# A change to a kernel

A Trainium2 kernel in Tile for eight cores. Each change is traced through the code before it is run; then its result is given, and at the end why.

## The inputs

The reference program's inputs, by name, type and shape, before any split over the cores:

~~~text
x: bfloat16 [64, 32, 256]
ctx_512: bfloat16 [64, 257, 128]
L0_xattn_Wq: bfloat16 [256, 1024]
L0_xattn_Wk: bfloat16 [128, 1024]
L0_xattn_Wv: bfloat16 [128, 1024]
L0_xattn_Wo: bfloat16 [1024, 256]
L0_xattn_bo: bfloat16 [256]
L0_attn_Wq: bfloat16 [256, 256]
L0_attn_bq: bfloat16 [256]
L0_attn_Wk: bfloat16 [256, 256]
L0_attn_bk: bfloat16 [256]
L0_attn_Wv: bfloat16 [256, 256]
L0_attn_bv: bfloat16 [256]
L0_attn_Wo: bfloat16 [256, 256]
L0_attn_bo: bfloat16 [256]
L0_attn_nrope_freq: bfloat16 [1]
L0_ffn_Wr: bfloat16 [8, 256]
L0_ffn_br: bfloat16 [8]
L0_ffn_Wl1: bfloat16 [8, 256, 1024]
L0_ffn_bl1: bfloat16 [8, 1024]
L0_ffn_Wl2: bfloat16 [8, 512, 256]
L0_ffn_bl2: bfloat16 [8, 256]
L0_ffn_biases_N: bfloat16 [8]
~~~

## The kernel

This version passes the check below.

~~~python
import math
import concourse.bass as bass
from concourse import mybir
F32 = mybir.dt.float32
BF16 = mybir.dt.bfloat16
U32 = mybir.dt.uint32
I32 = mybir.dt.int32
AF = mybir.ActivationFunctionType
OP = mybir.AluOpType
AX = mybir.AxisListType
NB = 8
NQ = 32
NK = 257
KT = [(0, 86), (86, 86), (172, 85)]
H = 16
NE = 8
def input_shard_spec():
    s8 = ("core_a", "core_b", "hbm")
    return {"x": (s8, None, None), "ctx_512": (s8, None, None)}
def kernel(tc, ins, outs):
    nc = tc.nc
    x_d, ctx_d = ins["x"], ins["ctx_512"]
    out_d = outs[0]
    P = 128
    import contextlib
    with contextlib.ExitStack() as es:
        wp = es.enter_context(tc.tile_pool(name="wp", bufs=1))
        wk = es.enter_context(tc.tile_pool(name="wk", bufs=2))
        ps = es.enter_context(tc.tile_pool(name="ps", bufs=1, space=bass.MemoryType.PSUM))
        def psS(shape, dt=F32, name="psS"):
            return ps.tile(shape, dt, tag="S", bufs=3, name=name)
        def psT(shape, dt=F32, name="psT"):
            return ps.tile(shape, dt, tag="T", bufs=2, name=name)
        def psO(shape, dt=F32, name="psO"):
            return ps.tile(shape, dt, tag="O", bufs=1, name=name)
        def psM(shape, dt=F32, name="psM", c=0):
            return ps.tile(shape, dt, tag=f"M{c}", bufs=1, name=name)
        frq = wp.tile([P, 1], BF16, name="frq")
        x_sb = wp.tile([P, 2, 256], BF16, name="x_sb")
        wk_sb = wp.tile([P, 1024], BF16, name="wk_sb")
        wq_sb = wp.tile([P, 2, 1024], BF16, name="wq_sb")
        ctx_sb = wp.tile([P, NB, 3, 128], BF16, name="ctx_sb")
        wv_sb = wp.tile([P, 1024], BF16, name="wv_sb")
        wo_sb = wp.tile([P, 8, 256], BF16, name="wo_sb")
        w2_sb = wp.tile([P, 2, 768], BF16, name="w2_sb")
        wo2_sb = wp.tile([P, 2, 256], BF16, name="wo2_sb")
        def load_ctx(eng, kt, hf):
            k0, kn = KT[kt]
            eng.dma_start(out=ctx_sb[:kn, 4 * hf:4 * hf + 4, kt, :], in_=ctx_d[4 * hf:4 * hf + 4, k0:k0 + kn, :].rearrange("b p c -> p b c"))
        brow = wp.tile([1, 256 + 768 + 256], BF16, name="brow")
        rrow = wp.tile([1, 2, 2 * NE], BF16, name="rrow")
        nc.vector.memset(rrow[:], 0.0)
        wr_sb = wp.tile([NE, 256], BF16, name="wr_sb")
        bl1_sb = wp.tile([64, 128], BF16, name="bl1_sb")
        bl2_sb = wp.tile([NE, 256], BF16, name="bl2_sb")
        nc.sync.dma_start(out=x_sb[:], in_=x_d[:, :, :].rearrange("b q d -> (b q) d").rearrange("(h p) d -> p h d", p=P))
        nc.scalar.dma_start(out=frq[:], in_=ins["L0_attn_nrope_freq"][:].unsqueeze(0).to_broadcast([P, 1]))
        nc.sync.dma_start(out=wq_sb[:], in_=ins["L0_xattn_Wq"].rearrange("(k p) n -> p k n", p=P))
        nc.scalar.dma_start(out=wk_sb[:], in_=ins["L0_xattn_Wk"][:, :])
        for kt in range(3):
            load_ctx(nc.sync, kt, 0)
        for kt in range(3):
            load_ctx(nc.sync, kt, 1)
        nc.sync.dma_start(out=wv_sb[:], in_=ins["L0_xattn_Wv"][:, :])
        nc.sync.dma_start(out=wo_sb[:], in_=ins["L0_xattn_Wo"].rearrange("(k p) n -> p k n", p=P))
        nc.sync.dma_start(out=brow[:, 0:256], in_=ins["L0_xattn_bo"][:].unsqueeze(0))
        for i, n in enumerate(["Wq", "Wk", "Wv"]):
            nc.sync.dma_start(out=w2_sb[:, :, i * 256:(i + 1) * 256], in_=ins["L0_attn_" + n].rearrange("(k p) n -> p k n", p=P))
        for off, n in [(256, "L0_attn_bq"), (512, "L0_attn_bk"), (768, "L0_attn_bv"), (1024, "L0_attn_bo")]:
            nc.sync.dma_start(out=brow[:, off:off + 256], in_=ins[n][:].unsqueeze(0))
        nc.sync.dma_start(out=wo2_sb[:], in_=ins["L0_attn_Wo"].rearrange("(k p) n -> p k n", p=P))
        nc.sync.dma_start(out=wr_sb[:], in_=ins["L0_ffn_Wr"][:, :])
        nc.sync.dma_start(out=bl1_sb[:], in_=ins["L0_ffn_bl1"].rearrange("e (k p) -> (e k) p", p=P))
        nc.sync.dma_start(out=rrow[:, 1, NE:2 * NE], in_=ins["L0_ffn_biases_N"][:].unsqueeze(0))
        for a in range(2):
            nc.sync.dma_start(out=rrow[:, 0, a * NE:(a + 1) * NE], in_=ins["L0_ffn_br"][:].unsqueeze(0))
        nc.sync.dma_start(out=bl2_sb[:], in_=ins["L0_ffn_bl2"][:, :])
        wl1_sb, wl2_sb = [], []
        for e in range(NE):
            a = wp.tile([P, 2, 1024], BF16, name=f"wl1_{e}")
            nc.sync.dma_start(out=a[:], in_=ins["L0_ffn_Wl1"][e].rearrange("(k p) n -> p k n", p=P))
            wl1_sb.append(a)
            b = wp.tile([P, 4, 256], BF16, name=f"wl2_{e}")
            nc.sync.dma_start(out=b[:], in_=ins["L0_ffn_Wl2"][e].rearrange("(k p) n -> p k n", p=P))
            wl2_sb.append(b)
        nc.scalar.preload_act_table_set("silu_and_others")
        def make_ident(t, n):
            nc.gpsimd.memset(t, 0.0)
            nc.gpsimd.affine_select(out=t, in_=t, compare_op=OP.not_equal, fill=1.0, base=0, pattern=[[-1, n]], channel_multiplier=1)
        warm = wp.tile([P, 512], BF16, name="warm")
        nc.vector.memset(warm[:], 0.0)
        idb = wp.tile([P, P], BF16, name="idb")
        make_ident(idb[:], P)
        mhalf = wp.tile([P, 2], F32, name="mhalf")
        nc.gpsimd.memset(mhalf[:], -0.5)
        iota_p = wp.tile([P, 1], I32, name="iota_p")
        nc.gpsimd.iota(iota_p[:], pattern=[[0, 1]], base=0, channel_multiplier=1)
        io8i = wp.tile([P, 16], I32, name="io8i")
        nc.gpsimd.iota(io8i[:], pattern=[[1, 16]], base=0, channel_multiplier=0)
        ones_r = wp.tile([1, P], BF16, name="ones_r")
        nc.gpsimd.memset(ones_r[:], 1.0)
        idf = wp.tile([P, P], F32, name="idf")
        make_ident(idf[:], P)
        Pts = []
        for i in range(3):
            t = wp.tile([P, 4, NK + 1], BF16, name=f"Pt{i}")
            nc.gpsimd.memset(t[:, :, NK:NK + 1], 0.0)
            Pts.append(t)
        def layernorm(src, out_ap, tagp):
            st = wk.tile([P, 6], F32, tag=tagp + "st", name="st")
            nc.vector.bn_stats(out=st[:], in_=src)
            mv = wk.tile([P, 2], F32, tag=tagp + "mv", name="mv")
            nc.vector.bn_aggr(out=mv[:], in_=st[:])
            ve = wk.tile([P, 1], F32, tag=tagp + "ve", name="ve")
            nc.vector.tensor_scalar(out=ve[:], in0=mv[:, 1:2], scalar1=1e-5, scalar2=None, op0=OP.add)
            rs = wk.tile([P, 1], F32, tag=tagp + "rs", name="rs")
            nc.gpsimd.tensor_tensor(out=rs[:], in0=ve[:], in1=mhalf[:, 0:1], op=OP.pow)
            yield
            nc.vector.tensor_scalar(out=out_ap, in0=src, scalar1=mv[:, 0:1], scalar2=rs[:, 0:1], op0=OP.subtract, op1=OP.mult)
        def mm(out, lhsT, rhs, start=True, stop=True):
            nc.tensor.matmul(out, lhsT, rhs, start=start, stop=stop)
        ENG = mybir.EngineType
        xn1T = wp.tile([P, 2, 2, P], BF16, name="xn1T")
        wkT = wp.tile([P, 8, P], BF16, name="wkT")
        ctxT = wp.tile([P, NB, NK + 1], BF16, name="ctxT")
        qT = wp.tile([P, 2, 8, P], BF16, name="qT")
        QT = wp.tile([P, NB, H, NQ], BF16, name="QT")
        mv1 = wp.tile([P, 2, 2], F32, name="mv1")
        ve1 = wp.tile([P, 2], F32, name="ve1")
        rs1 = wp.tile([P, 2], F32, name="rs1")
        pos_i = wp.tile([P, 1], I32, name="pos_i")
        posf = wp.tile([P, 1], F32, name="posf")
        io16 = wp.tile([P, 16], F32, name="io16")
        nexp = wp.tile([P, 16], F32, name="nexp")
        base_t = wp.tile([P, 1], F32, name="base_t")
        base_b = wp.tile([P, 16], F32, name="base_b")
        ang = wp.tile([P, 16], F32, name="ang")
        acs = wp.tile([P, 16], F32, name="acs")
        sn = wp.tile([P, 16], F32, name="sn")
        cs = wp.tile([P, 16], F32, name="cs")
        ropeC = wp.tile([P, 2, 16], F32, name="ropeC")
        ropeS = wp.tile([P, 2, 16], F32, name="ropeS")
        mask4f = wp.tile([P, 4], F32, name="mask4f")
        mask4 = wp.tile([P, 4, NQ], BF16, name="mask4")
        def ctx_tr(b):
            pt = psT([P, 3, 86], BF16, name="ctxps")
            for kt, (k0, kn) in enumerate(KT):
                nc.tensor.transpose(pt[:, kt, :kn], ctx_sb[:kn, b, kt, :], idb[:kn, :kn])
            nc.vector.tensor_copy(out=ctxT[:, b, 0:NK], in_=pt[:].rearrange("p a b -> p (a b)")[:, 0:NK])
        def xn_tr(hf):
            xn = wk.tile([P, 256], BF16, tag="xn1", name="xn1")
            nc.vector.tensor_scalar(out=xn[:], in0=x_sb[:, hf, :], scalar1=mv1[:, hf, 0:1], scalar2=rs1[:, hf:hf + 1], op0=OP.subtract, op1=OP.mult)
            pt = psM([P, 2, P], BF16, name="xn1ps")
            for k in range(2):
                nc.tensor.transpose(pt[:, k, :], xn[:, k * P:(k + 1) * P], idb[:])
            nc.vector.tensor_copy(out=xn1T[:, :, hf, :], in_=pt[:])
        def q_proj(hf, g):
            pq = psS([P, 4, P], name="pq")
            for i in range(4):
                for k in range(2):
                    mm(pq[:, i, :], wq_sb[:, k, (4 * g + i) * P:(4 * g + i + 1) * P], xn1T[:, k, hf, :], k == 0, k == 1)
            (nc.scalar.copy if g == 0 else nc.vector.tensor_copy)(out=qT[:, hf, 4 * g:4 * g + 4, :], in_=pq[:])
        def qk_proj(hf, g, par):
            pq = psS([P, 4, P], name="pq2")
            for i in range(4):
                mm(pq[:, i, :], wkT[par * 64:(par + 1) * 64, 4 * g + i, :], qT[par * 64:(par + 1) * 64, hf, 4 * g + i, :])
            dst = QT[:, 4 * hf:4 * hf + 4].rearrange("p b (k two) q -> p two k b q", two=2)[:, par, 4 * g:4 * g + 4]
            src = pq[:].rearrange("p i (b q) -> p i b q", q=NQ)
            if par == 0 and (g, hf) != (0, 0):
                nc.scalar.mul(out=dst, in_=src, mul=0.125)
            else:
                nc.vector.tensor_scalar(out=dst, in0=src, scalar1=0.125, scalar2=None, op0=OP.mult)
        def startup():
            wps = psM([P, 512], name="wps")
            for i in range(8):
                mm(wps[:], warm[:, 0:P], warm[:])
            for hf in range(2):
                st = wk.tile([P, 6], F32, tag="st1", name="st1")
                nc.vector.bn_stats(out=st[:], in_=x_sb[:, hf, :])
                nc.vector.bn_aggr(out=mv1[:, hf, :], in_=st[:])
            nc.vector.tensor_scalar(out=ve1[:], in0=mv1[:, :, 1], scalar1=1e-5, scalar2=None, op0=OP.add)
            nc.gpsimd.tensor_tensor(out=rs1[:], in0=ve1[:], in1=mhalf[:], op=OP.pow)
            nc.scalar.activation(out=base_t[:], in_=frq[:], func=AF.Tanh, scale=0.5)
            nc.vector.tensor_copy(out=io16[:], in_=io8i[:])
            nc.vector.tensor_scalar(out=nexp[:], in0=io16[:], scalar1=-1.0 / 16.0, scalar2=None, op0=OP.mult)
            nc.vector.tensor_scalar(out=base_b[:], in0=base_t[:].to_broadcast([P, 16]), scalar1=1700.0, scalar2=10000.0, op0=OP.mult, op1=OP.add)
            nc.gpsimd.tensor_tensor(out=ang[:], in0=base_b[:], in1=nexp[:], op=OP.pow)
            nc.vector.tensor_scalar(out=pos_i[:], in0=iota_p[:], scalar1=31, scalar2=None, op0=OP.bitwise_and)
            nc.vector.tensor_scalar(out=posf[:], in0=pos_i[:], scalar1=2.0 * math.pi / 31.0, scalar2=None, op0=OP.mult)
            xn_tr(0)
            pt = psT([P, 8, P], BF16, name="wkps")
            for k in range(8):
                nc.tensor.transpose(pt[:, k, :], wk_sb[:, k * P:(k + 1) * P], idb[:])
            q_proj(0, 0)
            nc.vector.tensor_copy(out=wkT[:], in_=pt[:])
            nc.vector.tensor_scalar(out=ang[:], in0=ang[:], scalar1=posf[:, 0:1], scalar2=-math.pi, op0=OP.mult, op1=OP.add)
            PI_ = 3.1415925
            nc.vector.tensor_scalar(out=ang[:], in0=ang[:], scalar1=PI_, scalar2=-PI_, op0=OP.min, op1=OP.max)
            nc.vector.tensor_scalar(out=acs[:], in0=ang[:], scalar1=-1.0, scalar2=None, op0=OP.mult)
            nc.vector.tensor_tensor(out=acs[:], in0=acs[:], in1=ang[:], op=OP.min)
            nc.vector.tensor_scalar(out=acs[:], in0=acs[:], scalar1=math.pi / 2, scalar2=None, op0=OP.add)
            nc.scalar.activation(out=sn[:], in_=ang[:], func=AF.Sin)
            nc.scalar.activation(out=cs[:], in_=acs[:], func=AF.Sin)
            nc.scalar.preload_act_table_set("exp_and_others")
            q_proj(0, 1)
            qk_proj(0, 0, 0)
            qk_proj(0, 0, 1)
            ctx_tr(0)
            qk_proj(0, 1, 0)
            qk_proj(0, 1, 1)
            ctx_tr(1)
        def late_consts():
            for i in range(2):
                nc.vector.tensor_scalar(out=ropeC[:, i, :], in0=cs[:], scalar1=-1.0, scalar2=None, op0=OP.mult)
            nc.vector.tensor_copy(out=ropeS[:, 0, :], in_=sn[:])
            nc.vector.tensor_scalar(out=ropeS[:, 1, :], in0=sn[:], scalar1=-1.0, scalar2=None, op0=OP.mult)
            nc.vector.tensor_reduce(out=mask4f[:], in_=idf[:].rearrange("p (b k) -> p b k", k=32), axis=AX.X, op=OP.add)
            nc.gpsimd.tensor_copy(out=mask4[:], in_=mask4f[:].unsqueeze(2).to_broadcast([P, 4, NQ]))
        x3all = wp.tile([P, 2, 8, 256], BF16, name="x3all")
        wrT = wp.tile([P, 2, 2, NE], BF16, name="wrT")
        bl1T = wp.tile([P, 64], F32, name="bl1T")
        def prep_router():
            pt = psM([P, 2, NE], BF16, name="wrps")
            for k in range(2):
                nc.tensor.transpose(pt[:, k, :], wr_sb[:, k * P:(k + 1) * P], idb[:NE, :NE])
            nc.vector.tensor_copy(out=wrT[:], in_=pt[:].unsqueeze(2).to_broadcast([P, 2, 2, NE]))
            pt = psM([P, 64], BF16, name="blps")
            nc.tensor.transpose(pt[:], bl1_sb[:], idb[:64, :64])
            nc.vector.tensor_copy(out=bl1T[:], in_=pt[:])
        ao = [wp.tile([P, 8, P], BF16, name=f"ao{hf}") for hf in range(2)]
        st = {}
        last_exp, pe_exp = [None], [None]
        def stB(b, t):
            hf, bb = divmod(b, 4)
            Pt = Pts[b % 3]
            if t == 0:
                st[b] = (wk.tile([P, 4], F32, tag="nm", bufs=3, name="nm"), wk.tile([P, 4], F32, tag="sm", bufs=3, name="sm"), wk.tile([P, 4], F32, tag="rc", bufs=3, name="rc"))
            nm, sm, rc = st[b]
            s = psS([P, NK], name="s")
            mm(s[:], QT[:, b, 4 * t:4 * t + 4, :].rearrange("p h q -> p (h q)"), ctxT[:, b, 0:NK])
            nc.vector.tensor_reduce(out=nm[:, t:t + 1], in_=s[:], axis=AX.X, op=OP.max, negate=True)
            last_exp[0] = nc.scalar.activation(out=Pt[:, t, 0:NK], in_=s[:], func=AF.Exp, bias=nm[:, t:t + 1], accum_out=sm[:, t:t + 1])
        def stN(b, u, eng=None):
            Pt = Pts[b % 3]
            nm, sm, rc = st[b]
            t = 2 * u
            nc.vector.reciprocal(out=rc[:, t:t + 2], in_=sm[:, t:t + 2])
            if eng is None:
                nc.gpsimd.tensor_tensor(out=Pt[:, t:t + 2, 0:NK], in0=Pt[:, t:t + 2, 0:NK], in1=rc[:, t:t + 2].unsqueeze(2).to_broadcast([P, 2, NK]), op=OP.mult)
            else:
                for w in range(t, t + 2):
                    nc.vector.tensor_scalar(out=Pt[:, w, 0:NK], in0=Pt[:, w, 0:NK], scalar1=rc[:, w:w + 1], scalar2=None, op0=OP.mult)
        def stC(b, u):
            Pt = Pts[b % 3]
            if u == 0:
                st[b, "PT"] = wk.tile([P, 3, 512], BF16, tag="PT", bufs=2, name="PT")
            pt = psT([86, 3, 256], BF16, name="ptps")
            for t in range(2):
                for kt in range(3):
                    nc.tensor.transpose(pt[:, kt, t * P:(t + 1) * P], Pt[:, 2 * u + t, kt * 86:(kt + 1) * 86], idb[:])
            nc.vector.tensor_copy(out=st[b, "PT"][:86, :, u * 256:(u + 1) * 256], in_=pt[:])
        def stO(b):
            PT = st[b, "PT"]
            o = psO([P, H, NQ], name="o")
            for kt, (k0, kn) in enumerate(KT):
                mm(o[:].rearrange("p h q -> p (h q)"), ctx_sb[:kn, b, kt, :], PT[:kn, kt, :], kt == 0, kt == 2)
            OT = wk.tile([P, H, NQ], BF16, tag="OT", bufs=2, name="OT")
            nc.scalar.copy(out=OT[:], in_=o[:])
            st[b, "OT"] = OT
        def stD(b):
            hf, bb = divmod(b, 4)
            OT = st[b, "OT"]
            pv = psO([P, 8, NQ], name="pv")
            for par in range(2):
                for i in range(8):
                    h = 2 * i + par
                    mm(pv[par * 64:(par + 1) * 64, i, :], wv_sb[:, h * 64:(h + 1) * 64], OT[:, h, :])
            nc.scalar.copy(out=ao[hf][:, :, bb * NQ:(bb + 1) * NQ], in_=pv[:])
        def xattn_gen():
            for i in range(10):
                c = i - 1
                d = i - 2
                if i < 8:
                    stB(i, 0)
                if 0 <= c < 8:
                    stN(c, 1, 1 if c == 7 else None)
                if i < 8:
                    stB(i, 1)
                yield
                if d >= 0:
                    stO(d)
                    yield
                if i < 8:
                    stB(i, 2)
                if 0 <= c < 8:
                    stC(c, 0)
                    yield
                if i < 8:
                    stB(i, 3)
                    stN(i, 0)
                yield
                if d >= 0:
                    stD(d)
                    if d == 3:
                        yield "D3"
                if 0 <= c < 8:
                    stC(c, 1)
                if i + 2 < 8:
                    ctx_tr(i + 2)
                yield
            yield "D7"
        def xproj(hf):
            px = psM([P, 256], name="px", c=hf)
            mm(px[:], ones_r[:], brow[:, 0:256], True, False)
            for k in range(8):
                mm(px[:], ao[hf][:, k, :], wo_sb[:, k, :], False, k == 7)
            x1 = wk.tile([P, 256], F32, tag="x1", name="x1")
            nc.vector.tensor_tensor(out=x1[:], in0=px[:], in1=x_sb[:, hf, :], op=OP.add)
            return x1
        def selfattn(hf, x1):
            xn = wk.tile([P, 256], BF16, tag="xn2", name="xn2")
            yield from layernorm(x1[:], xn[:], "l2")
            yield
            pt = psM([P, 2, P], BF16, name="xn2ps", c=hf)
            for k in range(2):
                nc.tensor.transpose(pt[:, k, :], xn[:, k * P:(k + 1) * P], idb[:])
            xT = wk.tile([P, 2, P], BF16, tag="xn2T", name="xn2T")
            nc.scalar.copy(out=xT[:], in_=pt[:])
            yield
            pqk = psM([P, 8, 64], name="pqk", c=hf)
            pqkf = pqk[:].rearrange("p h d -> p (h d)")
            mm(pqkf, ones_r[:], brow[:, 256:768], True, False)
            for k in range(2):
                mm(pqkf, xT[:, k, :], w2_sb[:, k, 0:512], False, k == 1)
            pv = psM([P, 256], name="pv2", c=hf)
            mm(pv[:], ones_r[:], brow[:, 768:1024], True, False)
            for k in range(2):
                mm(pv[:], xT[:, k, :], w2_sb[:, k, 512:768], False, k == 1)
            v = wk.tile([P, 256], BF16, tag="v", name="v")
            nc.scalar.copy(out=v[:], in_=pv[:])
            qk = wk.tile([P, 8, 64], BF16, tag="qk", name="qk")
            nc.scalar.copy(out=qk[:, :, 0:32], in_=pqk[:, :, 0:32])
            t1 = wk.tile([P, 8, 2, 16], F32, tag="t1", name="t1")
            t2 = wk.tile([P, 8, 2, 16], F32, tag="t2", name="t2")
            sp = pqk[:, :, 32:64].rearrange("p h (t j) -> p h t j", t=2)
            nc.vector.tensor_tensor(out=t1[:], in0=sp, in1=ropeC[:].unsqueeze(1).to_broadcast([P, 8, 2, 16]), op=OP.mult)
            nc.vector.tensor_tensor(out=t2[:], in0=sp[:, :, ::-1, :], in1=ropeS[:].unsqueeze(1).to_broadcast([P, 8, 2, 16]), op=OP.mult)
            nc.vector.tensor_tensor(out=qk[:, :, 32:64].rearrange("p h (t j) -> p h t j", t=2), in0=t1[:], in1=t2[:], op=OP.add)
            yield
            pt = psM([64, 8, P], BF16, name="qkps", c=hf)
            for h in range(8):
                nc.tensor.transpose(pt[:, h, :], qk[:, h, :], idb[:])
            qkT = wk.tile([64, 8, P], BF16, tag="qkT", name="qkT")
            nc.vector.tensor_copy(out=qkT[:, 0:5], in_=pt[:, 0:5])
            nc.scalar.copy(out=qkT[:, 5:8], in_=pt[:, 5:8])
            yield
            sc = psM([P, 4, NQ], name="sc", c=hf)
            for b in range(4):
                for h in range(4):
                    mm(sc[b * 32:(b + 1) * 32, h, :], qkT[:, h, b * 32:(b + 1) * 32], qkT[:, 4 + h, b * 32:(b + 1) * 32])
            mx = wk.tile([P, 4], F32, tag="mx", name="mx")
            nc.vector.tensor_reduce(out=mx[:], in_=sc[:], axis=AX.X, op=OP.max)
            sd = wk.tile([P, 4, NQ], F32, tag="sd", name="sd")
            nc.vector.tensor_tensor(out=sd[:], in0=sc[:], in1=mx[:].unsqueeze(2).to_broadcast([P, 4, NQ]), op=OP.subtract)
            yield
            pe = wk.tile([P, 4, NQ], F32, tag="pe", name="pe")
            if hf == 0:
                pe_exp[0] = nc.scalar.activation(out=pe[:], in_=sd[:], func=AF.Exp, scale=0.125)
            else:
                tt = wk.tile([P, 4, NQ], F32, tag="tt", name="tt")
                nc.scalar.activation(out=tt[:], in_=sd[:], func=AF.Tanh, scale=0.0625)
                dn = wk.tile([P, 4, NQ], F32, tag="dn", name="dn")
                nc.vector.tensor_scalar(out=dn[:], in0=tt[:], scalar1=-1.0, scalar2=1.0, op0=OP.mult, op1=OP.add)
                nc.vector.reciprocal(out=dn[:], in_=dn[:])
                nc.vector.scalar_tensor_tensor(out=pe[:], in0=tt[:], scalar=1.0, in1=dn[:], op0=OP.add, op1=OP.mult)
            yield
            sm = wk.tile([P, 4], F32, tag="sm2", name="sm2")
            nc.vector.tensor_reduce(out=sm[:], in_=pe[:], axis=AX.X, op=OP.add)
            nc.vector.reciprocal(out=sm[:], in_=sm[:])
            at = wk.tile([P, 4, NQ], BF16, tag="at", name="at")
            nc.vector.tensor_tensor(out=at[:], in0=pe[:], in1=sm[:].unsqueeze(2).to_broadcast([P, 4, NQ]), op=OP.mult)
            aT = wk.tile([P, 4, NQ], BF16, tag="aT", name="aT")
            nc.vector.transpose(out=aT[:].rearrange("p h q -> p (h q)"), in_=at[:].rearrange("p h q -> p (h q)"))
            bd = wk.tile([P, 4, 4, NQ], BF16, tag="bd", name="bd")
            nc.vector.tensor_tensor(out=bd[:], in0=aT[:].unsqueeze(2).to_broadcast([P, 4, 4, NQ]), in1=mask4[:].unsqueeze(1).to_broadcast([P, 4, 4, NQ]), op=OP.mult)
            yield
            po = psM([P, 2, P], name="po", c=hf)
            for h in range(4):
                mm(po[(h % 2) * 64:(h % 2) * 64 + 64, h // 2, :], v[:, h * 64:(h + 1) * 64], bd[:, h].rearrange("p b q -> p (b q)"))
            ao = wk.tile([P, 2, P], BF16, tag="ao2", name="ao2")
            nc.scalar.copy(out=ao[:], in_=po[:])
            yield
            px = psM([P, 256], name="px2", c=hf)
            mm(px[:], ones_r[:], brow[:, 1024:1280], True, False)
            for k in range(2):
                mm(px[:], ao[:, k, :], wo2_sb[:, k, :], False, k == 1)
            x2 = wk.tile([P, 256], F32, tag="x2", name="x2")
            nc.vector.tensor_tensor(out=x2[:], in0=px[:], in1=x1[:], op=OP.add)
            return x2
        def router(hf, x2):
            xn = wk.tile([P, 256], F32, tag="xn3", name="xn3")
            yield from layernorm(x2[:], xn[:], "l3")
            yield
            pt = psM([P, 2, P], F32, name="xn3ps", c=hf)
            for k in range(2):
                nc.tensor.transpose(pt[:, k, :], xn[:, k * P:(k + 1) * P], idf[:])
            xTb = wk.tile([P, 2, P], BF16, tag="xn3Tb", name="xn3Tb")
            nc.scalar.copy(out=xTb[:], in_=pt[:])
            xTl = wk.tile([P, 2, P], BF16, tag="xn3Tl", name="xn3Tl")
            nc.vector.tensor_tensor(out=xTl[:], in0=pt[:], in1=xTb[:], op=OP.subtract)
            yield
            pr = psM([P, 2, NE], F32, name="prt", c=hf)
            prf = pr[:].rearrange("p a e -> p (a e)")
            mm(prf, ones_r[:], rrow[:, 0], True, False)
            mm(prf, ones_r[:], rrow[:, 1], False, False)
            for k in range(2):
                mm(prf, xTb[:, k, :], wrT[:, k].rearrange("p a e -> p (a e)"), False, False)
            for k in range(2):
                mm(prf, xTl[:, k, :], wrT[:, k].rearrange("p a e -> p (a e)"), False, k == 1)
            yield
            t8 = wk.tile([P, 8], F32, tag="t8", name="t8")
            nc.vector.max(out=t8[:], in_=pr[:, 1])
            i8 = wk.tile([P, 8], U32, tag="i8", name="i8")
            nc.vector.max_index(out=i8[:], in_max=t8[:], in_values=pr[:, 1])
            if8 = wk.tile([P, 8], F32, tag="if8", name="if8")
            nc.vector.tensor_copy(out=if8[:], in_=i8[:])
            m2 = wk.tile([P, NE], F32, tag="m2", name="m2")
            nc.vector.tensor_scalar(out=m2[:], in0=io16[:, 0:8], scalar1=if8[:, 1:2], scalar2=None, op0=OP.is_equal)
            df = wk.tile([P, NE], F32, tag="df", name="df")
            nc.vector.scalar_tensor_tensor(out=df[:], in0=io16[:, 0:8], scalar=if8[:, 0:1], in1=m2[:], op0=OP.is_equal, op1=OP.subtract)
            dsx = wk.tile([P, NE], F32, tag="dsx", name="dsx")
            ds = wk.tile([P, 1], F32, tag="ds", name="ds")
            nc.vector.scalar_tensor_tensor(out=dsx[:], in0=df[:], scalar=1.0, in1=pr[:, 0], op0=OP.mult, op1=OP.mult, accum_out=ds[:])
            yield
            th = wk.tile([P, 1], F32, tag="th", name="th")
            nc.scalar.activation(out=th[:], in_=ds[:], func=AF.Tanh, scale=0.5)
            yield
            sm = wk.tile([P, NE], F32, tag="sm3", name="sm3")
            nc.vector.scalar_tensor_tensor(out=sm[:], in0=m2[:], scalar=2.0, in1=df[:], op0=OP.mult, op1=OP.add)
            ew = wk.tile([P, NE], BF16, tag="ew", name="ew")
            nc.vector.scalar_tensor_tensor(out=ew[:], in0=df[:], scalar=th[:, 0:1], in1=sm[:], op0=OP.mult, op1=OP.add)
            yield
            G = wk.tile([P, NE, P], BF16, tag="G", name="G")
            for g in range(2):
                pg = psM([P, 4, P], name="pg", c=hf)
                for i in range(4):
                    mm(pg[:, i, :], ew[:, 4 * g + i:4 * g + i + 1].to_broadcast([P, P]), idb[:])
                nc.scalar.mul(out=G[:, 4 * g:4 * g + 4, :], in_=pg[:], mul=0.5)
            yield
            pw = psM([NE, P], BF16, name="pw", c=hf)
            nc.tensor.transpose(pw[:], ew[:], idb[:])
            ewT = wk.tile([NE, P], BF16, tag="ewT", name="ewT")
            nc.vector.tensor_scalar(out=ewT[:], in0=pw[:], scalar1=0.5, scalar2=None, op0=OP.mult)
            return xTb, G, ewT, x2
        def expert_gen(hf, xTb, G, ewT, x2):
            y = (psO if hf == 0 else psM)([P, 256], name="y")
            mm(y[:], ewT[:], bl2_sb[:], True, False)
            pend = []
            def ymm(e, u):
                for k in range(4):
                    mm(y[:], u[:, k, :], wl2_sb[e][:, k, :], False, e == NE - 1 and k == 3)
            for e in range(NE):
                pa = psS([P, 4, P], name="pa")
                sa = wk.tile([P, 4, P], BF16, tag="sa", bufs=3, name="sa")
                sg = wk.tile([P, 4, P], BF16, tag="sg", bufs=3, name="sg")
                u = wk.tile([P, 4, P], BF16, tag="u", bufs=3, name="u")
                pe_bias = False
                nsp = 2 if hf == 0 else 0
                def up(p, off):
                    if pe_bias:
                        c = e * 8 + off
                        mm(p[:].rearrange("p a b -> p (a b)"), bl1_sb[:], idb[:64, c:c + 4].unsqueeze(2).to_broadcast([64, 4, P]), True, False)
                    for i in range(4):
                        for k in range(2):
                            mm(p[:, i, :], wl1_sb[e][:, k, (off + i) * P:(off + i + 1) * P], xTb[:, k, :], k == 0 and not pe_bias, k == 1 and (i == 3 or not pe_bias))
                up(pa, 0)
                if pe_bias:
                    nc.scalar.activation(out=sa[:], in_=pa[:], func=AF.Silu)
                else:
                    for i in range(4):
                        nc.scalar.activation(out=sa[:, i, :], in_=pa[:, i, :], func=AF.Silu, bias=bl1T[:, e * 8 + i:e * 8 + i + 1])
                if hf == 1 and e == NE - 1:
                    nc.vector.tensor_tensor(out=sg[:], in0=sa[:], in1=G[:, e, :].unsqueeze(1).to_broadcast([P, 4, P]), op=OP.mult)
                else:
                    for g in range(2):
                        nc.gpsimd.tensor_tensor(out=sg[:, 2 * g:2 * g + 2], in0=sa[:, 2 * g:2 * g + 2], in1=G[:, e, :].unsqueeze(1).to_broadcast([P, 2, P]), op=OP.mult)
                yield
                pb = psT([P, 4, P], name="pb1")
                up(pb, 4)
                yield
                if len(pend) > 1:
                    ymm(*pend.pop(0))
                if pe_bias:
                    nc.vector.tensor_tensor(out=u[:], in0=pb[:], in1=sg[:], op=OP.mult)
                else:
                    if nsp:
                        bs = wk.tile([P, 2, P], BF16, tag="bs", bufs=3, name="bs")
                        for i in range(nsp):
                            nc.scalar.activation(out=bs[:, i, :], in_=pb[:, i, :], func=AF.Identity, bias=bl1T[:, e * 8 + 4 + i:e * 8 + 5 + i])
                        nc.vector.tensor_tensor(out=u[:, 0:nsp, :], in0=bs[:], in1=sg[:, 0:nsp, :], op=OP.mult)
                    for i in range(nsp, 4):
                        nc.vector.scalar_tensor_tensor(out=u[:, i, :], in0=pb[:, i, :], scalar=bl1T[:, e * 8 + 4 + i:e * 8 + 5 + i], in1=sg[:, i, :], op0=OP.add, op1=OP.mult)
                pend.append((e, u))
                yield
            while pend:
                ymm(*pend.pop(0))
            nc.vector.tensor_tensor(out=x3[hf][:], in0=y[:], in1=x2[:], op=OP.add)
            yield
        x3 = [wp.tile([P, 256], BF16, name=f"x3_{hf}") for hf in range(2)]
        def gather(hf):
            with tc.collective(replica_groups=[list(range(8))], shared_outs=[x3all[:, hf]], sems=1) as cc:
                (recv,) = cc.sems
                cc.remote_dma_broadcast_einops(x3all[:, hf], x3[hf][:], remote_sem=recv, repeat="R p f -> S p R f")
                cc.wait_inc(recv, 16, acquire=[x3all[:, hf]])
            ov = out_d[:, :, :].rearrange("b q d -> (b q) d").rearrange("(r h p) d -> h p r d", h=2, p=P)
            nc.sync.dma_start(out=ov[hf], in_=x3all[:, hf])
        res = {}
        def chain_gen(hf):
            x1 = xproj(hf)
            yield
            x2 = yield from selfattn(hf, x1)
            yield
            res[hf] = yield from router(hf, x2)
        def prep_gen():
            xn_tr(1)
            yield
            for g in range(2):
                q_proj(1, g)
                yield
            for g in range(2):
                for par in range(2):
                    qk_proj(1, g, par)
                    yield
            late_consts()
            yield
            prep_router()
        def merge(main, sides, ratio, until=None):
            cnt = 0
            for tag in main:
                cnt += 1
                if tag is not None:
                    if tag == until:
                        return
                if cnt % ratio == 0 and sides:
                    if next(sides[0], "end") == "end":
                        sides.pop(0)
        def drain(sides):
            while sides:
                for g in list(sides):
                    if next(g, "end") == "end":
                        sides.remove(g)
        with tc.manual_schedule(engines={ENG.PE, ENG.DVE, ENG.Activation, ENG.Pool}):
            startup()
        if True:
            xg = xattn_gen()
            next(xg)
            next(xg)
            sides = [prep_gen()]
            merge(xg, sides, 1, "D3")
            sides.append(chain_gen(0))
            drain(sides)
            sides = []
            merge(xg, sides, 1, "D7")
            c1 = chain_gen(1)
            while 0 not in res:
                pass
            with tc.issue_after(pe_exp[0].ins), tc.issue_after(last_exp[0].ins):
                nc.scalar.preload_act_table_set("silu_and_others")
            drain([c1])
            wp2 = psS([P, 512], name="wp2")
            for i in range(26):
                mm(wp2[:, 0:256].rearrange("p (a b) -> p a b", a=8), warm[:, 0:P], ao[1][:, :, 64:96])
            merge(expert_gen(0, *res[0]), [], 2)
            merge(expert_gen(1, *res[1]), [], 2)
        gather(0)
        gather(1)
~~~

## The check

Each version is built for the chip and then run in the instruction-level simulator with its race detector on. The run must end, and the outputs must be finite and agree with the reference within bounds. A version can fail by a data race, a semaphore race, a deadlock, NaN or inf, wrong values, a read of memory that it has not written, or a refusal by the build. The simulator fills memory that was never written with NaN and refuses most reads of bytes that still belong to an earlier tile. Tile gives a tile its slot at its first write; tiles of one tag take their slots in the order in which the code first writes them, while other ready work may be reordered; a deadlock over slots is found when the kernel is built.

## Change 1, to the kernel above

~~~diff
--- before.py
+++ after.py
@@ -566,11 +566,15 @@
                 pass
             with tc.issue_after(pe_exp[0].ins), tc.issue_after(last_exp[0].ins):
                 nc.scalar.preload_act_table_set("silu_and_others")
-            drain([c1])
+            for _ in range(4):
+                next(c1)
             wp2 = psS([P, 512], name="wp2")
             for i in range(26):
                 mm(wp2[:, 0:256].rearrange("p (a b) -> p a b", a=8), warm[:, 0:P], ao[1][:, :, 64:96])
-            merge(expert_gen(0, *res[0]), [], 2)
+            with tc.manual_schedule(engines={ENG.PE, ENG.DVE, ENG.Activation}):
+                s1 = [c1]
+                merge(expert_gen(0, *res[0]), s1, 1)
+                drain(s1)
             merge(expert_gen(1, *res[1]), [], 2)
         gather(0)
         gather(1)
~~~

### Trace

1. The diff, in order.
   - `drain([c1])` becomes four `next(c1)` calls. These touch tag M1, the `wk` tags of the chain, and ACT, PE and DVE work of half 1.
   - `wp2` and its 26 matmuls are unchanged and use tag S. They now follow only part of the chain.
   - A `tc.manual_schedule` block over PE, DVE and Activation (not Pool) encloses `merge(expert_gen(0, ...), s1, 1)` and `drain(s1)`. Expert tags are S, T, O, `sa`, `sg`, `u` and `bs`; the chain uses M1.
   - `expert_gen(1, ...)` stays outside the block.

2. Is `res[1]` set before `expert_gen(1, *res[1])`? `c1` yields once after `xproj`, ten times in `selfattn`, once after it, and eight times in `router`. Four are consumed before the block. `expert_gen(0)` yields 3 x 8 + 1 = 25 times at ratio 1, so `c1` finishes inside `merge`, and `drain(s1)` is there for any remainder. The store to `res[hf]` runs first, which settles the question.

3. Do the PSUM banks overlap? S has 3, T has 2, and O, M0 and M1 have one each, which makes 8. `y` of half 0 takes O, last used by `pv` of `stD(7)`, whose only reader is the copy into `ao`. The chain of half 1 passes `c=hf` everywhere, so it stays on M1. `y` of half 1 takes M0, whose last tile is half 0's `pw`. Two live accumulation groups never share a bank here.

4. Do the expert rings hold? `u` has 3 slots. At e=2 `pend` holds e=0 and e=1; `ymm` pops e=0, then `u` of e=2 is written to the third slot. At e=3 the first write needs e=0's slot, whose readers, the `ymm` matmuls, were issued one expert earlier. At e=7 it is the same. `sa` and `sg` are read by the `u` of their own expert. No cycle arises in these.

5. What part of `c1` falls inside the block? Next 1 ends after `x1`. Next 2 ends inside `layernorm` after the `pow`. Next 3 ends after `xn`. Next 4 writes `xn2ps`, copies `xT` and yields. The fifth `next`, the first from `merge`, therefore starts at `pqk = psM([P, 8, 64], name="pqk", c=hf)`, inside the manual block.

6. Within that fifth stage, can program order on ACT and PE be kept? Tag M1 has `bufs=1`. The code writes `pqk` (three matmuls), then `pv = psM([P, 256], name="pv2", c=hf)` with its matmuls. Both need the single M1 slot, so the first write of `pv2` must follow the release of `pqk`, which follows all readers of `pqk`: `nc.scalar.copy(out=qk[:, :, 0:32], in_=pqk[:, :, 0:32])` and the two DVE products from `sp`.

7. ACT code order is `nc.scalar.copy(out=v[:], in_=pv[:])` first and the `qk` copy second. Chain under fixed order: the `v` copy needs the `pv2` matmuls; these need M1 free; M1 needs the `qk` copy done; the `qk` copy stands behind the `v` copy on ACT. That closes a loop of two engines and one slot.

8. Why did the same lines work before? Outside a manual block, ready work may be reordered, so ACT could take the `qk` copy ahead of the blocked `v` copy; PE could stay at `pv2` until the slot came free. Half 0's chain is still outside the block and keeps that freedom. For half 1, Activation is named in `engines={ENG.PE, ENG.DVE, ENG.Activation}`, which pins the written order. The `startup()` block contains no such pair: its M0 tiles `wps` and `xn1ps` come one after the other, with the reader of `xn1ps` after its writer.

9. Remaining places. `wp2` reads columns 64:96 of `ao[1]`, written by `stD(6)`, and its result is unread. Tanh of half 1 after the silu preload is issued in the same relation as before; the Trainium skill says the compiler places a table load before an activation that needs one, so values are not at risk.

10. Weighing: indices, rings and banks hold up, but the M1 handover from `pqk` to `pv2` cannot be satisfied once ACT keeps written order. It does not depend on timing. The forecast is a deadlock over the slot, found when the kernel is built.

Verdict before the run: it deadlocks (chance of passing: 4 in 100).

### Result

The version deadlocked.

~~~text
concourse.bass_interp.DeadlockException: Deadlock detected!
Tile pv2_1186 (needed by I-1187, InstMatmult from kernel.py::121) is waiting for a slot of tag 'M1' of pool 'ps' (bufs=1); all of that tag's slots are held by pqk_1182.
If the tiles on a line above must be live at the same time, raise bufs= for their tag or give some of them another tag.
Core 0, ins I-1188, InstMatmult from kernel.py::121 deadlocked waiting for instruction I-1187, InstMatmult from kernel.py::121 to start in instruction I-1188
Core 0, ins I-1189, InstMatmult from kernel.py::121 deadlocked waiting for instruction I-1188, InstMatmult from kernel.py::121 to start in instruction I-1189
Core 0, ins I-1191, InstTensorCopy from kernel.py::340 deadlocked waiting for instruction I-1189, InstMatmult from kernel.py::121 to complete in instruction I-1191
Core 0, ins I-1193, InstTensorCopy from kernel.py::342 deadlocked waiting for instruction I-1191, InstTensorCopy from kernel.py::340 to start in instruction I-1193
Core 0, ins I-1196, InstTensorTensor from kernel.py::346 deadlocked waiting for instruction I-1193, InstTensorCopy from kernel.py::342 to complete in instruction I-1196
Core 0, ins I-1197, InstTensorTensor from kernel.py::347 deadlocked waiting for instruction I-1193, InstTensorCopy from kernel.py::342 to complete in instruction I-1197
Core 0, ins I-1197, InstTensorTensor from kernel.py::347 deadlocked waiting for instruction I-1196, InstTensorTensor from kernel.py::346 to start in instruction I-1197
Core 0, ins I-1198, InstTensorTensor from kernel.py::348 deadlocked waiting for instruction I-1197, InstTensorTensor from kernel.py::347 to complete in instruction I-1198
Core 0, ins I-1198, InstTensorTensor from kernel.py::348 deadlocked waiting for instruction I-1196, InstTensorTensor from kernel.py::346 to complete in instruction I-1198
Core 0, ins I-1200, InstMatmult from kernel.py::121 deadlo
~~~

## Why change 1 failed

Another version passed the same check. Against the failing version:

~~~diff
--- before.py
+++ after.py
@@ -571,7 +571,7 @@
             wp2 = psS([P, 512], name="wp2")
             for i in range(26):
                 mm(wp2[:, 0:256].rearrange("p (a b) -> p a b", a=8), warm[:, 0:P], ao[1][:, :, 64:96])
-            with tc.manual_schedule(engines={ENG.PE, ENG.DVE, ENG.Activation}):
+            with tc.manual_schedule(engines={ENG.PE}):
                 s1 = [c1]
                 merge(expert_gen(0, *res[0]), s1, 1)
                 drain(s1)
~~~

The loop lies in one stage of `selfattn`, run for half 1 inside the new manual block. `pqk` and `pv2` both take tag M1, which has one slot.

The first `pv2` matmul, I-1187, waits for the slot that `pqk_1182` holds. That slot is freed only after all readers of `pqk`, among them the ACT copy `nc.scalar.copy(out=qk[:, :, 0:32], in_=pqk[:, :, 0:32])`, I-1193. The code writes `nc.scalar.copy(out=v[:], in_=pv[:])`, I-1191, before it. I-1193 waits for I-1191 to start, and I-1191 waits for I-1189, the last `pv2` matmul. I-1189 waits through I-1188 for I-1187. The DVE products I-1196 and I-1197 hang on I-1193 as well.

The rule comes from the message: with `ENG.Activation` in `engines=`, ACT kept written order. In the kernel before the change the same lines ran outside any manual block, where ready work may be reordered, so the `qk` copy could go ahead of the `v` copy.

The repair narrows the set to `{ENG.PE}`. Dropping `ENG.Activation` removes the edge from I-1191 to I-1193, which cures the cycle rather than silencing a check. Whether dropping DVE matters is not run; no DVE order edge is needed to close the loop.

On a chip. The build stops while the instructions are being ordered, so no program exists and nothing reaches a chip.

The trace in hindsight. The forecast was right, for the real cause. Steps 6 and 7 decided it: one M1 slot, and the `v` copy written before the `qk` copy on a pinned ACT queue. The message confirms both edges.

Step 2 is false in one count: "ten times in `selfattn`". The code gives nine: one in `layernorm`, then one each after it and after `xT`, `qk`, `qkT`, `sd`, `pe`, `bd` and `ao2`. Its conclusion stands: 1 + 9 + 1 + 8 is 19 yields, four taken early, so 15 remain against 25. Step 4 says that `sa` is read by the `u` of its expert. It is read only by the product into `sg`, and `u` reads `sg`; the finding that no cycle arises in these rings is not affected.

That `manual_schedule` pins each named engine's order was an inference from the name; the wait of I-1193 for I-1191 to start settles it for ACT.

To carry over. When a stage is moved into a block that fixes an engine's order, check each single-slot tag used twice in it: every reader of the first tile on that engine must be written before any instruction on that engine that waits on the second tile.
